# A change to a kernel

A Trainium2 kernel in raw Bass. Each change is traced through the code before it is run; then its result is given, and at the end why.

## The inputs

The reference program's inputs, by name, type and shape:

~~~text
r_x: float32 [1024, 2048]
ids: int32 [1024, 4]
tbl_0: float32 [1000, 4]
tbl_1: float32 [1000, 4]
tbl_2: float32 [10000, 4]
tbl_3: float32 [1000, 4]
W_top1: float32 [2560, 512]
b_top1: float32 [512]
W_top2: float32 [512, 256]
b_top2: float32 [256]
W_top3: float32 [256, 1]
L0_rec_er_W1: float32 [2048, 2048]
L0_rec_er_b1: float32 [2048]
L0_rec_er_g1: float32 [2048]
L0_rec_er_be1: float32 [2048]
L0_rec_er_W2: float32 [2048, 2048]
L0_rec_er_b2: float32 [2048]
L0_rec_ei_W1: float32 [2048, 2048]
L0_rec_ei_b1: float32 [2048]
L0_rec_ei_g1: float32 [2048]
L0_rec_ei_be1: float32 [2048]
L0_rec_ei_W2: float32 [2048, 2048]
L0_rec_ei_b2: float32 [2048]
L0_rec_Wq_r: float32 [512, 512]
L0_rec_bq_r: float32 [512]
L0_rec_Wq_i: float32 [512, 512]
L0_rec_bq_i: float32 [512]
L0_rec_Wk_r: float32 [512, 512]
L0_rec_bk_r: float32 [512]
L0_rec_Wk_i: float32 [512, 512]
L0_rec_bk_i: float32 [512]
L0_rec_Wv_r: float32 [512, 512]
L0_rec_bv_r: float32 [512]
L0_rec_Wv_i: float32 [512, 512]
L0_rec_bv_i: float32 [512]
L0_rec_Wo_r: float32 [512, 512]
L0_rec_bo_r: float32 [512]
L0_rec_Wo_i: float32 [512, 512]
L0_rec_bo_i: float32 [512]
L0_rec_int_Wr: float32 [4, 512, 512]
L0_rec_int_Wi: float32 [4, 512, 512]
L0_rec_meas_Mr: float32 [512, 512]
L0_rec_meas_Mi: float32 [512, 512]
L0_rec_post_W: float32 [512, 512]
L0_rec_post_b: float32 [512]
L0_rec_post_g: float32 [512]
L0_rec_post_be: float32 [512]
~~~

## The kernel

This version passes the check below. Parts that the changes do not touch are left out, as marked.

~~~python
from contextlib import ExitStack
import concourse.bass as bass
from concourse import mybir
ALU = mybir.AluOpType
ACT = mybir.ActivationFunctionType
AX = mybir.AxisListType
F32 = mybir.dt.float32
F32R = mybir.dt.float32r
BF16 = mybir.dt.bfloat16
I32 = mybir.dt.int32
P = 128
BATCH = 1024
IN = 2048
HID = 2048
D = 512
N = 4
H = 8
HD = D // H
TOP1 = 512
TOP2 = 256
NT = BATCH // P
HALF = BATCH // 2
# ... lines 23 to 30 stand in the diff
KT = IN // P
DT = D // P
UNIT = KT * P
QC = UNIT // 4
EPS_LN = 1e-5
EPS_MAG = 1e-8
PHASES = [
    dict(kind="G1", job=0),
    dict(kind="TX", half=0, merge=0),
    dict(kind="G1", job=1, ln=0),
    dict(kind="G2", job=0, merge=1, load_x=1),
    dict(kind="G1", job=2, ln=1),
    dict(kind="G2", job=1, merge=2),
    dict(kind="G1", job=3, ln=2),
    dict(kind="G2", job=2, merge=3, normalize=3),
    dict(kind="TX", half=1, ln=3),
    dict(kind="G2", job=3),
# ... lines 48 to 117 left out
    out["ring_r"] = sb("ring_r", [P, RING, UNIT])
# ... lines 119 to 124 left out
    out["pb"] = sb("pb", [P, 6 * CH])
    out["x_t"] = sb("x_t", [P, DT, P])
    out["pair_zero"] = sb("pair_zero", [P, 6, D], BF16)
    out["ta"] = sb("ta", [P, D])
# ... lines 129 to 132 left out
    out["sup"] = sb("sup", [P, 2, D])
    out["small"] = sb("small", [P, 8])
# ... lines 135 to 142 left out
    out["x1"] = sb("x1", [P, TOP1])
    out["rows"] = sb("rows_sb", [P, 3 * D])
    return out
def encode(nc, ctx, place, dram, common, att, loaded):
    if True:
        def sb(name, shape, dt=F32):
            return place.enter_context(nc.sbuf_tensor(name, shape, dt))
        def sem(name):
            return ctx.enter_context(nc.semaphore(name))
# ... lines 152 to 154 left out
        with ExitStack() as same:
            early_split = same.enter_context(nc.sbuf_tensor("early_split", [P, 2, 3072], F32))
            early_sum = same.enter_context(nc.sbuf_tensor("early_sum", [P, 2, 3072], F32))
# ... lines 158 to 171 left out
        bank = [place.enter_context(nc.psum_tensor(f"bank{i}", [P, 512], F32)) for i in range(8)]
# ... lines 173 to 246 left out
        def qkv_slot(e):
            at = raw[:, 8 * e:8 * e + 6, :].rearrange("p a c -> p (a c)")
            return at[:, 0:UNIT // 2], at[:, UNIT // 2:UNIT], at[:, UNIT:3 * UNIT // 2], at[:, UNIT // 2:3 * UNIT // 2]
        def split_at(k):
            at = early_split[:, k % 2, :]
            return at[:, 0:1024], at[:, 1024:2048], at[:, 2048:3072], at[:, 1024:3072]
        def sum_at(k):
            at = early_sum[:, k % 2, :]
# ... lines 255 to 260 left out
        def load_early(sp, k):
# ... lines 262 to 266 left out
            if (name, a) == ("wmeas", 2):
                sp.wait_ge(sum_stored[h], 16)
                src = dram["wsum"][N, :, 1024 * h:1024 * h + 1024]
            else:
                src = half_of((WO if name == "wo" else MEAS) + a, h)
            sp.dma_start(split_at(k)[0], src).then_inc(split_loaded[k % 2], 16)
# ... lines 273 to 293 left out
        def sync(sp):
            sp.dma_start(w_raw[:, 0, 0:QC], dram["w1r"][0, :, 0:QC]).then_inc(w_piece, 16)
            for q in range(4):
                if q < 2:
                    for c in range(2):
                        at = slice(4 * q + 2 * c, 4 * q + 2 * c + 2)
                        sp.dma_start(raw[:, at, :], dram["x"][0, :, at, :]).then_inc(x0_loaded[2 * q + c], 16)
                        if c == 0:
                            first_quarter(sp, q)
                else:
                    first_quarter(sp, q)
                    at = slice(4 * q, 4 * q + 4)
                    sp.dma_start(raw[:, at, :], dram["x"][0, :, at, :]).then_inc(x0_loaded[q + 2], 16)
            sp.dma_start(vecs[:, :, :], dram["vecs"]).then_inc(vecs_loaded, 16)
            for ph in PHASES:
                name = "wtx" if ph["kind"] == "TX" else ("w1" if ph["kind"] == "G1" else "w2") + "ri"[ph["job"] % 2]
                def load(i, e, first, last, ph=ph, name=name):
# ... lines 311 to 315 left out
                    src = dram[name]
                    m = 2 * i + e
                    src = src[m, :, :] if isinstance(m, int) else src[bass.ds(m, 1), :, :].rearrange("a p c -> p (a c)")
                    sp.dma_start(w_raw[:, e, :], src).then_inc(w_loaded[e], 16)
# ... lines 320 to 329 left out
                    if splits(ph, i):
# ... lines 331 to 333 left out
                        src = dram["ws2"]
                        src = src[i, :, half] if isinstance(i, int) else \
                            src[bass.ds(i, 1), :, half].rearrange("a p c -> p (a c)")
                        sp.dma_start(qkv_slot(e)[0], src).then_inc(split_loaded[e], 16)
# ... lines 338 to 360 left out
                    if ph is PHASES[0] and 2 * i + e >= KT - 2 * LATE:
                        t, z = divmod(2 * i + e - (KT - 2 * LATE), 2)
                        sp.wait_ge(xl_ready, KT)
                        at = HT - LATE + t
                        sp.dma_start(dram["late_x"][t, z].rearrange("p (k c) -> p k c", k=KT),
                                     (x_hi, x_lo)[z][:, :, at * P:(at + 1) * P].bitcast(F32)).then_inc(late_x_stored, 16)
# ... lines 367 to 375 left out
        def scalar(act):
            def tx_out(ph, tiles):
                for bt in tiles:
# ... lines 379 to 383 left out
                    act.copy(stage[:, slot, :], tx_banks[ph["half"]][bt][:, :]).then_inc(acc_evacuated, 1)
                    act.wait_ge(acc_evacuated, ph["acc"] + bt + 1)
                    act.dma_start(dram["t1x"][HT * ph["half"] + bt], stage[:, slot, :]).then_inc(stored[slot], 16)
            def split_first(q, units=(0, 1)):
                for u in units:
# ... lines 389 to 397 left out
                    act.copy(w_hi[:, k % 4, :], w_raw[:, u, q * QC:(q + 1) * QC]).then_inc(wh_ready, 1)
            def split_w(slot, u_base, i, q):
# ... lines 400 to 402 left out
                act.copy(w_hi[:, q, :], w_raw[:, slot, q * QC:(q + 1) * QC]).then_inc(wh_ready, 1)
# ... lines 404 to 409 left out
            def hi_tile(t, c, odd):
                act.wait_ge(ln_gelu, c + 1)
                act.copy(slab(h_hi, t), gelu_bank[odd][:, :]).then_inc(ln_hi, 1)
# ... lines 413 to 416 left out
            act.copy(x_stage[:, 0:1], eps[:, :]).then_inc(consts, 1)
            split_first(0, (0,))
            for kt in range(KT):
                if kt in x0_piece:
                    act.wait_ge(x0_loaded[x0_piece[kt]], 16)
                act.copy(x_hi[:, kt, :], raw[:, kt, :]).then_inc(xh_ready, 1)
# ... lines 423 to 425 left out
            for ph in PHASES:
                ln, merge_of = ph.get("ln"), ph.get("merge")
                def step(i, e, first, last, ph=ph, ln=ln, merge_of=merge_of):
# ... lines 429 to 461 left out
                    if ph.get("load_x"):
# ... lines 463 to 466 left out
                        act.copy(slab(x_hi, m), x_stage[:, :]).then_inc(xh_ready, 1)
# ... lines 468 to 476 left out
                    if ph["kind"] == "G1":
# ... lines 478 to 487 left out
                        act.activation(sq_bank[:, :], dev[:, :], ACT.Square).then_inc(sq_ready, 1)
                        if early(ph, i, e) is not None:
# ... lines 490 to 493 left out
                            act.copy(split_at(k)[1].bitcast(F32R), split_at(k)[0]).then_inc(split_hi, 1)
                    else:
# ... lines 496 to 511 left out
                        if splits(ph, i):
                            src, to_hi, _, _ = qkv_slot(e)
# ... lines 514 to 516 left out
                            act.copy(to_hi.bitcast(F32R), src).then_inc(split_hi, 1)
# ... lines 518 to 520 left out
        def vector(dve):
# ... lines 522 to 530 left out
            def lo_x(i, src, c):
                dve.wait_ge(xh_ready, c + 1)
                dve.tensor_tensor(slab(x_lo, i), src, slab(x_hi, i), ALU.subtract).then_inc(xl_ready, 1)
            def merge_lanes(job, parts=range(4)):
                if 0 in parts:
                    dve.wait_ge(stat_done, KT * (job + 1))
                    link(dve.tensor_tensor(dev[:, :], lane_sum[:, :], lane_sum[:, :], ALU.mult))
                    dve.scalar_tensor_tensor(lane_sum[:, :], lane_sum[:, :], 1.0 / KT, raw[:, 0, :], ALU.mult,
                                             ALU.add).then_inc(lane_mean_ready, 1)
# ... lines 540 to 544 left out
                if 2 in parts:
                    link(dve.tensor_tensor(dev[:, :], dev[:, :], dev[:, :], ALU.mult))
                    dve.scalar_tensor_tensor(lane_sq[:, :], lane_sq[:, :], 1.0 / KT, dev[:, :], ALU.mult,
                                             ALU.add).then_inc(lane_var_ready, 1)
# ... lines 549 to 573 left out
            for ph in PHASES:
                ln, merge_of = ph.get("ln"), ph.get("merge")
                def step(i, e, first, last, ph=ph, ln=ln, merge_of=merge_of):
# ... lines 577 to 611 left out
                    if ph["kind"] == "G2":
                        dve.wait_ge(s_hi_made, 2 * i + (KT * ph["job"] + e + 1))
                        dve.scalar_tensor_tensor(stage[:, 1, :], bank[e][:, :], col(B2, ph["job"] % 2, m),
                                                 stage[:, 0, :], ALU.add, ALU.subtract).then_inc(acc_evacuated, 1)
                        if splits(ph, i):
                            src, to_hi, to_lo, _ = qkv_slot(e)
                            dve.wait_ge(split_hi, 2 * i + (EARLY_JOBS + e + 1))
                            dve.tensor_tensor(to_lo, src, to_hi, ALU.subtract).then_inc(split_lo, 1)
                    if spread:
                        merge_lanes(merge_of, [1] if e == 0 else [3])
                    if ph["kind"] == "G1":
# ... lines 623 to 629 left out
                        dve.tensor_tensor(lane_sq[:, :], lane_sq[:, :], sq_bank[:, :], ALU.add).then_inc(stat_done, 1)
                        if early(ph, i, e) is not None:
# ... lines 632 to 635 left out
                            dve.tensor_tensor(sum_at(k)[2], sum_at(k)[0], sum_at(k)[1], ALU.add).then_inc(sum_made, 1)
# ... lines 637 to 726 left out
def blend_units(i):
    inter, tail = i < NT, 2 <= i < NT + 2
    def meas(k):
        return [("meas", k, e) for e in range(2)] if tail else []
    def late(group):
        return [("tx", m, z) for m, z in LATE_UNITS[i - 2][group] if (i - 2, m, z) not in STAY] if i >= NT else []
    out = late(0)
    if inter:
        out += [("o", 0, 0), ("o", 0, 1)]
    out += meas(0) + meas(1)
    if inter:
        out += [("o", 1, 0), ("o", 1, 1)]
    out += meas(2)
    if inter:
        out += [("int", 0, 0), ("int", 1, 0), ("int", 0, 1), ("sum", 0, 0), ("int", 1, 1)]
    out += late(1)
    if i == NT + 1:
        out += [("top2", 0, 1)]
    out += late(2)
    if tail:
        out += [("post", 0, 0)]
    if i == NT + 1:
        out += late(3) + late(4)
# ... lines 750 to 753 left out
    if i == NT:
        out += late(3)
# ... lines 756 to 762 left out
def mix(nc, ctx, dram, common, att, blend, loaded, ends):
    if True:
        def sem(name):
            return ctx.enter_context(nc.semaphore("m_" + name))
# ... lines 767 to 770 left out
        bank = [ctx.enter_context(nc.psum_tensor(f"bank2_{i}", [P, 512], F32)) for i in range(8)]
        names = """consts2 ident_made neg_made gathered
            proj_done proj_free score_done score_free scored mag_ready exp_in exp_ready att_done
            t_done t_copied t_lo dve
            o_half o_done a_ready as_ready int_a rr_ready int_c int_done ri_ready
# ... lines 776 to 787 stand in the diff
            return bank[f % 3]
        def score_bank(f):
            return bank[3 + f % 4]
# ... lines 791 to 796 left out
        def ring_at(i, kind, a=0, b=0):
            k = PLACE[(i, kind, a, b)]
            return k % RING, 16 * (k // RING + 1)
        def released(i, kind, a, b):
            if kind == "meas":
                return [(S["meas_done"], 3 * (i - 2) + a + 1)]
            if kind == "o":
                return [(S["o_done"], 8 * i + 4 * (a + 1)) if b else (S["o_half"], 2 * i + a + 1)]
# ... lines 805 to 811 stand in the diff
        pb, x_t, pair_zero, sup, ta, small = (blend[k] for k in ("pb", "x_t", "pair_zero", "sup", "ta", "small"))
        y_all, ri_sb, work_b, pa, sup_t = (blend[k] for k in ("y_all", "ri", "work", "pa", "sup_t"))
        tb_low, rr_low, a_late = blend["tb_low"], blend["rr_low"], blend["a_late"]
        tb, x1, rows = (blend[k] for k in ("tb", "x1", "rows"))
        diag_last = a_t[:, 0].rearrange("p k d -> p (k d)").rearrange("p (i j c) -> p i j c", i=N, j=N)
# ... lines 817 to 827 stand in the diff
            return bank[3] if t == NT - 2 else bank[6]
        def topz_bank(t):
            return bank[3] if t == NT - 2 else bank[5]
        def top2_bank(t):
            return bank[2] if t == NT - 2 else bank[4]
        post_b, b_top1, b_top2, w3 = rows[:, 0:512], rows[:, 512:1024], rows[:, 1024:1280], rows[:, 1280:1536]
        def sync(sp):
# ... lines 835 to 841 left out
            def load_wo(part, e):
                sp.dma_start(wo[part][e][:, :], dram["wo"][part, e]).then_inc(wo_loaded[part][e], 16)
# ... lines 844 to 847 left out
            def load_stay(at):
                m, z = next(u[1:] for u, place in STAY.items() if place == at)
                sp.dma_start(stay_place(at), dram["wtx_words"][m, z]).then_inc(stay_loaded(at)[0], 16)
            def load_late_x(late):
                for z in range(2):
# ... lines 853 to 870 stand in the diff
                    sp.wait_ge(S["proj_done"], FILLS * (NT - 1) + 16)
                else:
# ... lines 873 to 880 left out
                elif kind == "meas":
                    sp.dma_start(ring_r[:, slot, :], dram["wmeas"][a, b]).then_inc(ring_loaded[slot], 16)
                elif kind == "tx":
                    sp.dma_start(ring_r[:, slot, :], dram["wtx_words"][a, b]).then_inc(ring_loaded[slot], 16)
                elif kind == "sum":
                    sp.dma_start(ring_f[:, slot, :], dram["wsum"][a]).then_inc(ring_loaded[slot], 16)
                else:
                    unit = {"int": INT + 2 * a + b, "post": POST, "topz": TOPZ, "top2": TOP2W}[kind]
                    size = DT * TOP2 if kind == "top2" else UNIT
# ... lines 890 to 893 left out
                if (kind, a, b) == ("meas", 1, 1) and i < NT:
                    if i > 2:
                        sp.wait_ge(S["h1_ready"], i - 2)
                    sp.dma_start(x1[:, :], dram["t1x"][ORDER[i - 2]]).then_inc(S["x1_loaded"], 16)
# ... lines 898 to 940 left out
            sp.dma_start(rows[:, :], dram["rows"]).then_inc(S["rows_loaded"], 16)
# ... lines 942 to 944 left out
            sp.dma_start(dram["out"], y_all[:, :]).then_inc(S["y_stored"], 16)
            sp.wait_ge(S["y_stored"], 16)
        def gpsimd(pool):
# ... lines 948 to 959 left out
            pool.wait_ge(S["sup_made"], 2 * (NT - 1))
            pool.wait_ge(S["squared"], N * (NT - 1))
            pool.memset(ones_last, 1.0).then_inc(S["diag_made"], 1)
        def scalar(act):
# ... lines 964 to 968 left out
            def evacuate(t, ft, idx):
# ... lines 970 to 973 left out
                src = fill_bank(f)
# ... lines 975 to 994 left out
            def evacuate_v(t, idx):
# ... lines 996 to 1000 left out
                act.copy(v_sb[:, n, part, :], fill_bank(f)[:, :]).then_inc(S["proj_free"], 1)
# ... lines 1002 to 1030 left out
            def copy_real(i, n):
                g = N * i + n
                act.wait_ge(S["int_a"], g + 1)
# ... lines 1034 to 1042 stand in the diff
            def unit_vectors(t):
                act.wait_ge(S["n2_ready"], t + 1)
                act.activation(work_b[:, 2048:4096], work_b[:, 0:2048], ACT.Abs_reciprocal_sqrt).then_inc(S["y_ready"], 1)
                act.wait_ge(S["y_ready"], t + 1)
                act.activation(pa[:, :], work_b[:, 2048:4096], ACT.Square).then_inc(S["ysq_ready"], 1)
            def sup_high(t, part):
                act.wait_ge(S["sup_transposed"], t + 1)
                if t:
# ... lines 1051 to 1057 stand in the diff
                    act.wait_ge(S["z_transposed"], t)
                elif t:
                    act.wait_ge(S["h1_transposed"], t)
                act.copy(tb[:, :], bank[6][:, :]).then_inc(S["sup_re"], 1)
            def diagonals():
                act.wait_ge(S["int_done"], N * NT)
                for i in range(N):
                    for j in range(N):
                        act.activation(diag_last[:, i, j, :], ident[:, :], ACT.Identity,
                                       scale=strength[:, NT - 1, i, j:j + 1]).then_inc(S["diag_made"], 1)
            def sup_sum_high(t):
                act.wait_ge(S["sup_sum"], t + 1)
# ... lines 1070 to 1076 stand in the diff
                act.copy(ta[:, :], bank[4][:, :]).then_inc(S["meas_re"], 1)
            def tail_squares(t):
                if t == NT - 1:
                    act.activation(small[:, 5:6], eps2[:, :], ACT.Sqrt)
                act.wait_ge(S["meas_parts"], t + 1)
                act.activation(tb[:, :], tb[:, :], ACT.Square).then_inc(S["meas_sq"], 1)
                if t == NT - 1:
                    act.wait_ge(S["meas_parts"], t + 2)
                act.activation(ta[:, :], ta[:, :], ACT.Square).then_inc(S["meas_sq"], 1)
            def tail_amplitude(t):
                act.wait_ge(S["amp_sq_ready"], t + 1)
                act.wait_ge(S["norm_ready"], t + 1)
                act.activation(tb[:, :], ta[:, :], ACT.Sqrt, scale=small[:, 6:7]).then_inc(S["amp_ready"], 1)
            def tail_amp_t(t):
                act.wait_ge(S["amp_transposed"], t + 1)
                act.copy(x_t[:, :, :].rearrange("p k c -> p (k c)"), bank[6][:, :]).then_inc(S["amp_t_ready"], 1)
            def tail_var(t):
                act.wait_ge(S["mean2_ready"], t + 1)
                act.activation(tb[:, :], ta[:, :], ACT.Square, bias=small[:, 2:3],
                               accum_out=small[:, 1:2]).then_inc(S["var2_ready"], 1)
            def tail_std(t):
                act.wait_ge(S["var2_ready"], t + 1)
                act.activation(small[:, 0:1], small[:, 1:2], ACT.Sqrt, bias=eps2[:, :],
                               scale=1.0 / D).then_inc(S["std2_ready"], 1)
# ... lines 1101 to 1105 left out
                       .then_inc(S["z_t_ready"], 1)
            def tail_h1_t(t):
                act.wait_ge(S["h1_transposed"], t + 1)
# ... lines 1109 to 1122 stand in the diff
                    unit_vectors(i - 1)
                if tail:
                    sup_sum_high(i - 2)
# ... lines 1126 to 1166 left out
                if i == 0:
                    turned(NT - 1, 7)
                if inter:
# ... lines 1170 to 1175 stand in the diff
        def vector(dve):
            class Steps:
                def __init__(self):
                    self.k = 0
                def step(self, ins):
                    self.k += 1
                    ins.then_inc(S["dve"], 1)
                    return self.k
                def wait(self, k):
                    if k:
                        dve.wait_ge(S["dve"], k)
            c = Steps()
            def extract(t, ft):
                for pair in range(2):
# ... lines 1190 to 1199 left out
                    for f, g, tmp in made:
                        dve.wait_ge(S["score_free"], f + 1)
                        c.step(dve.tensor_reduce(sc[:, ft, g].rearrange("p h k m -> p (h k m)"), tmp, AX.X, ALU.add))
            def softmax(t):
# ... lines 1204 to 1210 left out
                dve.scalar_tensor_tensor(work[:, 0:128], work[:, 0:128], EPS_MAG, work[:, 128:256], ALU.add,
                                         ALU.add).then_inc(S["scored"], 1)
# ... lines 1213 to 1218 left out
                a = c.step(dve.tensor_reduce(mx[:, :], mag, AX.X, ALU.add))
                c.wait(a)
                a = c.step(dve.reciprocal(mx[:, :], mx[:, :]))
# ... lines 1222 to 1224 left out
                for g in range(N):
                    for n in range(N):
                        src, dst = slice(n * 32, n * 32 + 32), slice(g * 32, g * 32 + 32)
                        a = c.step(dve.tensor_tensor(
                            w_att[dst, n, :, :].rearrange("p m (f h) -> p f h m", f=DT), mag_g[src, :, g],
# ... lines 1230 to 1288 left out
            def sum_parts(i, mt):
                dve.wait_ge(S["a_ready"], 8 * i + DT + mt + 1)
                dve.tensor_tensor(a_t[:, 2, mt, :], a_t[:, 0, mt, :], a_t[:, 1, mt, :], ALU.add)\
# ... lines 1292 to 1311 left out
            def sup_sum(t):
                dve.wait_ge(S["sup_lo_ready"], 3 * t + 2)
                dve.wait_ge(S["sup_re"], t + 1)
                dve.tensor_tensor(tb[:, :], tb[:, :], bank[7][:, :], ALU.add).then_inc(S["sup_sum"], 1)
# ... lines 1316 to 1319 left out
            def tail_parts(t):
                dve.wait_ge(S["meas_re"], t + 1)
                dve.wait_ge(S["meas_done"], 3 * t + 3)
                if t == NT - 1:
                    dve.tensor_tensor(tb[:, :], ta[:, :], bank[5][:, :], ALU.subtract).then_inc(S["meas_parts"], 1)
                    dve.wait_ge(S["meas_parts"], t + 1)
                else:
                    a = c.step(dve.tensor_tensor(tb[:, :], ta[:, :], bank[5][:, :], ALU.subtract))
                    c.wait(a)
                a = c.step(dve.tensor_tensor(ta[:, :], bank[6][:, :], ta[:, :], ALU.subtract))
                c.wait(a)
                dve.tensor_tensor(ta[:, :], ta[:, :], bank[5][:, :], ALU.subtract).then_inc(S["meas_parts"], 1)
            def tail_amp_sq(t):
                dve.wait_ge(S["meas_sq"], 2 * t + 2)
                dve.tensor_tensor(ta[:, :], ta[:, :], tb[:, :], ALU.add).then_inc(S["amp_sq_ready"], 1)
            def tail_x1(t):
                late = t - (NT - LATE)
# ... lines 1337 to 1343 stand in the diff
                dve.tensor_tensor(x1[:, :], x1[:, :] if late < 0 else bank[late][:, :], b_top1, ALU.add)\
                   .then_inc(S["x1_biased"], 1)
            def tail_mean(t):
                dve.wait_ge(S["post_done"], t + 1)
                a = c.step(dve.scalar_tensor_tensor(ta[:, :], bank[4][:, :], 1.0, post_b, ALU.mult, ALU.add,
                                                    accum_out=small[:, 7:8]))
                c.wait(a)
                dve.tensor_scalar(small[:, 2:3], small[:, 7:8], -1.0 / D, None,
                                  ALU.mult).then_inc(S["mean2_ready"], 1)
            def tail_z(t):
                dve.wait_ge(S["std2_ready"], t + 1)
                a = c.step(dve.reciprocal(small[:, 1:2], small[:, 0:1]))
                c.wait(a)
                dve.tensor_scalar(tb[:, :], ta[:, :], small[:, 2:3], small[:, 1:2], ALU.add, ALU.mult)\
                   .then_inc(S["z_ready"], 1)
            def tail_h1(t):
                dve.wait_ge(S["topz_done"], t + 1)
                dve.wait_ge(S["x1_biased"], t + 1)
                h1 = x1 if t == NT - 2 else tb
                a = c.step(dve.tensor_tensor(h1[:, :], topz_bank(t)[:, :], x1[:, :], ALU.add))
                c.wait(a)
# ... lines 1365 to 1371 stand in the diff
                a = c.step(dve.tensor_tensor(at[:, 0:TOP2], src[:, 0:TOP2], b_top2, ALU.add))
                c.wait(a)
                dve.scalar_tensor_tensor(at[:, TOP2:2 * TOP2], at[:, 0:TOP2], 0.0, w3, ALU.max, ALU.mult,
                                         accum_out=y_all[:, t:t + 1]).then_inc(S["y_done"], 1)
            t0, t1 = work_b[:, 0:2048], work_b[:, 2048:4096]
            newton = [0]
            def squares_sum(t):
                if t == 0:
                    dve.wait_ge(S["gathered"], 16 * NT * N)
                if t == NT - 1:
                    dve.wait_ge(S["squared"], N * t + 2)
                    c.step(dve.scalar_tensor_tensor(t0[:, 0:2 * D], t0[:, 0:2 * D], TINY, t1[:, 0:2 * D], ALU.max, ALU.add))
                    dve.wait_ge(S["squared"], N * t + N)
                    dve.scalar_tensor_tensor(t0[:, 2 * D:4 * D], t0[:, 2 * D:4 * D], TINY, t1[:, 2 * D:4 * D], ALU.max,
                                             ALU.add).then_inc(S["n2_ready"], 1)
                    return
                dve.wait_ge(S["squared"], N * t + N)
                dve.scalar_tensor_tensor(t0, t0, TINY, t1, ALU.max, ALU.add).then_inc(S["n2_ready"], 1)
            def zeros(t):
# ... lines 1391 to 1395 left out
                for f, k, apart in PAIRS:
                    c.step(dve.tensor_tensor(pair_zero[:, f:f + k, :], zero[:, 0:k, :], zero[:, apart:apart + k, :],
                                             ALU.add))
# ... lines 1399 to 1413 left out
            yy = pb[:, :].rearrange("p (j d) -> p j d", j=6)
            w = pb[:, 0:N * CH].rearrange("p (j d) -> p j d", j=N)
# ... lines 1416 to 1432 left out
            def pairs_last(e, between=None):
# ... lines 1434 to 1436 left out
                dve.tensor_tensor(x, x, pair_zero[:, :, cs], ALU.add).then_inc(S["xx_made"], 1)
            def superpose_last(e):
                cs = slice(e * CH, (e + 1) * CH)
                out = prod_last.rearrange("p (r j d) -> p r j d", r=2, j=N)
                dve.wait_ge(S["pair_w_made"], 2 * e + 2)
                c.wait(c.k)
                if e:
                    dve.wait_ge(S["sup_made"], 2 * (NT - 1) + 1)
                for pair in range(2):
                    js = slice(2 * pair, 2 * pair + 2)
                    for part in range(2):
                        ins = dve.tensor_tensor(out[:, part, js, :], ri_sb[:, (NT - 1) % 2, part, js, cs],
                                                bank[w_banks[e][pair]][:, :].rearrange("p (j d) -> p j d", j=2), ALU.mult)
                        a = c.step(ins)
                    if e == 0 and pair == 0:
                        c.wait(a)
                        dve.sem_inc(S["w_free"], 1)
                c.wait(a)
                a = c.step(dve.tensor_tensor(out[:, :, 0:2, :], out[:, :, 0:2, :], out[:, :, 2:4, :], ALU.add))
# ... lines 1456 to 1458 left out
                dve.tensor_tensor(sup[:, :, cs], out[:, :, 0, :], out[:, :, 1, :], ALU.add).then_inc(S["sup_made"], 1)
                dve.wait_ge(S["sup_made"], 2 * (NT - 1) + e + 1)
            def pair_weights(t):
                c.wait(c.k)
                last = {}
                for step in range(3):
                    for j in range(N):
# ... lines 1466 to 1468 left out
                        if step == 0:
                            ins = dve.tensor_scalar(w[:, j, :], f, s_ij, strength[:, t, j, j:j + 1], ALU.mult, ALU.add)
                        else:
                            c.wait(last[j])
                            ins = dve.scalar_tensor_tensor(w[:, j, :], f, s_ij, w[:, j, :], ALU.mult, ALU.add)
                        last[j] = c.step(ins)
                c.wait(last[3])
            def superpose(t, e):
# ... lines 1477 to 1481 left out
                a = c.step(dve.tensor_tensor(prod[:, :, 0:2, :], prod[:, :, 0:2, :], prod[:, :, 2:4, :], ALU.add))
# ... lines 1483 to 1485 left out
                dve.tensor_tensor(sup[:, :, cs], prod[:, :, 0, :], prod[:, :, 1, :], ALU.add).then_inc(S["sup_made"], 1)
                dve.wait_ge(S["sup_made"], 2 * t + e + 1)
            def norm(t):
                for part in range(2):
                    a = c.step(dve.scalar_tensor_tensor(t1[:, part * D:(part + 1) * D], sup[:, part, :], 1.0,
                                                        sup[:, part, :], ALU.mult, ALU.mult,
                                                        accum_out=small[:, 3 + part:4 + part]))
                c.wait(a)
                a = c.step(dve.scalar_tensor_tensor(small[:, 4:5], small[:, 3:4], EPS_MAG, small[:, 4:5], ALU.add,
                                                    ALU.add))
                if t:
# ... lines 1497 to 1502 stand in the diff
                    attend(NT - 1, 0, (1,))
                    turned(NT - 1, 0)
# ... lines 1505 to 1513 left out
                if ended:
                    tail_y(i - 3)
# ... lines 1516 to 1560 left out
                if tail:
                    tail_h1(i - 2)
                if i == 0:
# ... lines 1564 to 1570 stand in the diff
                if i == 1:
                    norm(i - 1)
            t = NT - 1
            squares_sum(t)
# ... lines 1575 to 1582 stand in the diff
            tail_parts(t - 1)
            phases(t, 2)
            tail_amp_sq(t - 1)
            pairs_last(0)
# ... lines 1587 to 1592 stand in the diff
            sup_sum(t)
            tail_x1(t - 1)
            tail_h1(t - 1)
# ... lines 1596 to 1599 left out
            tail_y(t - 1)
# ... lines 1601 to 1604 left out
            tail_y(t)
        def tensor(pe):
            def transposes(out, src, name):
                for k in range(DT):
                    ins = pe.transpose(out[:, k * P:(k + 1) * P], src[:, k * P:(k + 1) * P], ident[:, :])
# ... lines 1610 to 1615 left out
            def project(t, ft, idx):
# ... lines 1617 to 1622 left out
                elif f < 2:
# ... lines 1624 to 1697 left out
            def project_out(i, part, e):
                o = unit(i, "o", part, e, True).rearrange("p (j k c) -> p j k c", j=2, k=2).bitcast(F32R)
                if i == 0:
                    pe.wait_ge(wo_loaded[part][e], 16)
# ... lines 1702 to 1744 left out
            def sup_transpose(t):
                pe.wait_ge(S["sup_made"], 2 * t + 2)
# ... lines 1747 to 1753 left out
                transposes(bank[6], sup[:, 0, :], None)
                transposes(bank[7], sup[:, 1, :], "sup_transposed")
            def measure(t, k):
                if k == 0 and t == NT - 1:
                    pe.wait_ge(S["mean2_ready"], t)
                elif k == 0 and t:
                    pe.wait_ge(S["top2_ready"], t)
# ... lines 1761 to 1765 left out
                for e in range(2):
                    w = unit(t + 2, "meas", k, e, True).rearrange("p (j k c) -> p j k c", j=2, k=2).bitcast(F32R)
# ... lines 1768 to 1772 left out
            def weigh_last(e, pairs):
                x = xx_last[e].rearrange("p (j d) -> p j d", j=6)
                pe.wait_ge(S["xx_made"], e + 1)
                if (e, pairs[0]) == (1, 1):
                    pe.wait_ge(S["w_free"], 1)
                for pair in pairs:
                    for j in (2 * pair, 2 * pair + 1):
                        out = bank[w_banks[e][pair]][:, j % 2 * CH:(j % 2 + 1) * CH]
# ... lines 1781 to 1787 left out
                    mm.then_inc(S["pair_w_made"], 1)
            def weigh_own(e, pair):
                pe.wait_ge(S["diag_made"], 1 + N * N)
                pe.wait_ge(S["ri_ready"], N * NT)
                pe.matmul(bank[w_banks[e][pair]][:, 0:CH], diag_last[:, 2 * pair, 2 * pair, :], ones_last,
                          start=True, stop=False)
            def late_x(t, group):
                late = t - (NT - LATE)
                x = [wo[late][e][:, :].rearrange("p (k c) -> p k c", k=KT).bitcast(F32R) for e in range(2)]
                for m, z in LATE_UNITS[t][group]:
                    at = LATE_AT[(t, m, z)]
                    if (t, m, z) in STAY:
                        place = STAY[(t, m, z)]
                        pe.wait_ge(*stay_loaded(place))
                        w = stay_place(place)
                    else:
                        w = unit(t + 2, "tx", m, z, True)
                    w = w.rearrange("p (k c) -> p k c", k=4).bitcast(F32R)
# ... lines 1806 to 1812 stand in the diff
                            mm = pe.matmul(bank[late][:, :], x[e][:, 4 * m + kt, :], w[:, kt, :],
                                           start=at + kt + e == 0, stop=(at, kt, e) == (7, 3, 1 - z))
                    mm.then_inc(S["tx_done"], 1)
            def amp_transpose(t):
                pe.wait_ge(S["amp_ready"], t + 1)
# ... lines 1818 to 1825 left out
            def top1(t):
                w = tiles(unit(t + 2, "topz"))
                if t == NT - 2:
                    pe.wait_ge(S["sup_made"], 2 * (NT - 1) + 1)
# ... lines 1830 to 1833 left out
            def h1_transpose(t):
                pe.wait_ge(S["h1_ready"], t + 1)
                transposes(h1_bank(t), x1 if t == NT - 2 else tb, "h1_transposed")
            def top2(t):
                pe.wait_ge(S["h1_t_ready"], t + 1)
                w = unit(NT + 1, "top2", 0, 1) if t == NT - 2 else unit(t + 2, "top2")
                w = w[:, 0:DT * TOP2].rearrange("p (k c) -> p k c", k=DT)
                product_of(top2_bank(t)[:, 0:TOP2], lambda kt: x_t[:, kt, :], lambda kt: w[:, kt, :], "top2_done")
            for i in range(NT + 2):
                inter, tail = i < NT, i >= 2
                if inter:
                    project_out(i, 0, 0)
                    project_out(i, 0, 1)
                if i == 0:
# ... lines 1848 to 1855 stand in the diff
                if i == NT + 1:
                    h1_transpose(NT - 2)
# ... lines 1858 to 1870 left out
                    turn(NT - 1, 3)
                if inter:
# ... lines 1873 to 1878 stand in the diff
                    top2(NT - 2)
                if tail:
                    amp_transpose(i - 2)
# ... lines 1882 to 1885 left out
                if i >= NT:
                    late_x(i - 2, 2)
# ... lines 1888 to 1895 left out
                if i == NT + 1:
                    late_x(i - 2, 3)
# ... lines 1898 to 1917 left out
                if i == NT + 1:
                    late_x(i - 2, 4)
                if tail:
                    top1(i - 2)
                if i == NT:
                    late_x(i - 2, 3)
# ... lines 1924 to 1935 left out
def kernel(**inputs):
# ... lines 1937 to 1958 left out
    split = [qk_unit(ft) for ft in range(DT)] + [moving_unit(rec(n).T) for n in ("Wv_r", "Wv_i")]
# ... lines 1960 to 1982 left out
    dram = {k: nc.dram_tensor(k, v.shape, mybir.dt.from_np(v.dtype), kind="ExternalInput").ap()
            for k, v in arrays.items()}
    dram["s"] = nc.dram_tensor("s", (NT, 2, N, 2, P, 2 * 2 * P), F32, kind="Internal").ap()
    dram["wqkv"] = nc.dram_tensor("wqkv", (QKV_UNITS, 2, P, UNIT), F32, kind="Internal").ap()
    dram["wo"] = nc.dram_tensor("wo", (2, 2, P, UNIT), F32, kind="Internal").ap()
    dram["wmeas"] = nc.dram_tensor("wmeas", (3, 2, P, UNIT), F32, kind="Internal").ap()
    dram["wsum"] = nc.dram_tensor("wsum", (N + 1, P, UNIT), F32, kind="Internal").ap()
    dram["o"] = nc.dram_tensor("o", (NT, 2, 2, P, 2, DT // 2, D), F32, kind="Internal").ap()
    dram["late_x"] = nc.dram_tensor("late_x", (LATE, 2, P, KT * P), F32, kind="Internal").ap()
    dram["wtx_words"] = nc.dram_tensor("wtx_words", (4, 2, P, UNIT), F32, kind="Internal").ap()
    dram["t1x"] = nc.dram_tensor("t1x", (NT, P, TOP1), F32, kind="Internal").ap()
    dram["out"] = nc.dram_tensor("out", (P, NT), F32, kind="ExternalOutput").ap()
# ... lines 1995 to 2030 left out
~~~

## The check

Each version is built for the chip and then run in the instruction-level simulator with its race detector on. The run must end, and the outputs must be finite and agree with the reference within bounds. A version can fail by a data race, a semaphore race, a deadlock, NaN or inf, wrong values, a read of memory that it has not written, or a refusal by the build. The simulator fills memory that was never written with NaN and refuses most reads of bytes that still belong to an earlier tile. The race detector takes semaphore waits and drains, with what follows from them, as order. Queue order serves between TensorE's matmuls and transposes, except in the row-tile case below; on another engine it does not order a compute instruction's write after an earlier compute instruction's read, whatever the distance. It also counts as data races, when nothing orders them, two engines on one PSUM bank and 32-partition quadrant, reads included; two matmuls from different row tiles of one tiling mode into one bank and quadrant; and two Pool instructions in which different Q7 cores both read or both write the same 16 partitions, the cores being counted from each operand's start partition. A wait on an engine's compute instruction covers its earlier compute instructions. Most reads of SBUF or PSUM bytes last written under another tensor's name are refused, padding included.

## Change 1, to the kernel above

~~~diff
--- before.py
+++ after.py
@@ -23,8 +23,8 @@
 HT = HALF // P
 ORDER = (0, 1, 4, 5, 6, 7, 2, 3)
 LATE = 2
-LATE_UNITS = {NT - 2: ((), ((0, 0), (0, 1), (1, 0), (1, 1), (2, 0), (2, 1)), (), ((3, 1),), ((3, 0),)),
-              NT - 1: (((1, 0),), ((2, 0), (1, 1)), ((0, 1),), ((3, 0), (0, 0)), ((2, 1), (3, 1)))}
+LATE_UNITS = {NT - 2: (((1, 0), (2, 0)), ((0, 0), (0, 1), (1, 1), (2, 1)), (), ((3, 1),), ((3, 0),)),
+              NT - 1: (((1, 0), (2, 0)), ((1, 1), (2, 1)), ((0, 1),), ((3, 0), (0, 0)), ((3, 1),))}
 STAY = {(NT - 2, 1, 0): 1, (NT - 2, 2, 0): 2, (NT - 2, 3, 0): 0,
         (NT - 1, 1, 0): 1, (NT - 1, 2, 0): 2, (NT - 1, 3, 0): 0, (NT - 1, 1, 1): 3, (NT - 1, 2, 1): 4}
 LATE_AT = {(t, *u): k for t, groups in LATE_UNITS.items() for k, u in enumerate(sum(groups, ()))}
@@ -776,12 +776,12 @@
             squared n2_ready mask_made y_ready ysq_ready norm_ready sup_made sup_transposed sup_t_ready sup_lo_ready sup_re sup_sum sup_sum_t meas_done meas_re meas_parts meas_sq amp_sq_ready amp_ready
             amp_transposed amp_t_ready post_done mean2_ready var2_ready std2_ready z_ready
             z_transposed z_t_ready topz_done h1_ready h1_transposed h1_t_ready top2_done top2_ready y_done
-            diag_made xx_made pair_w_made w_free x1_loaded tx_done x1_biased rows_loaded y_stored""".split()
+            diag_made xx_made pair_w_made w_free norm_sums x1_loaded tx_done x1_biased rows_loaded y_stored""".split()
         S = {n: sem(n) for n in names}
         wo_loaded = [[sem(f"wo_loaded{part}{e}") for e in range(2)] for part in range(2)]
         o_stored = [sem(f"o_stored{k}") for k in range(2)]
         ring_loaded = [sem(f"ring_loaded{k}") for k in range(RING)]
-        late_w_loaded = [sem(f"late_w_loaded{k}") for k in range(3)]
+        late_w_loaded = [sem(f"late_w_loaded{k}") for k in range(2)]
         s_loaded, qk_loaded, v_loaded = loaded["s"], loaded["w_qk"], [sem(f"v_loaded{k}") for k in range(2)]
         FILLS, SCORES, TURNED = 24, 16, 8
         def fill_bank(f):
@@ -805,7 +805,7 @@
             if kind in ("int", "sum"):
                 return [(S["int_c" if kind == "sum" else ("int_a", "int_done")[b]], N * i + a + 1)]
             if kind == "tx":
-                return [(S["tx_done"], 8 * (i - NT) + LATE_AT[(i - 2, a, b)] + 1)]
+                return [(S["tx_done"], late_count(i - 2, LATE_AT[(i - 2, a, b)]))]
             return [(S[{"post": "post_done", "topz": "topz_done", "top2": "top2_done"}[kind]], i - 1 - b)]
         ring_f, ring_r, a_t, rr, zero = (blend[k] for k in ("ring_f", "ring_r", "a_t", "rr", "zero"))
         wo = blend["wo"]
@@ -817,11 +817,13 @@
         ri_free = ri_sb[:, NT % 2].rearrange("p r n d -> p (r n d)")
         xx_last = [work_b[:, 2048:2048 + 6 * CH], ri_free[:, 0:6 * CH]]
         ones_last, prod_last = ri_free[:, 6 * CH:7 * CH], ri_free[:, 8 * CH:16 * CH]
-        w_banks = [(2, 3), (1, 2)]
+        w_banks = [(2, 3), (5, 2)]
+        def late_count(t, at):
+            return at + 1 + (0 if at < 2 else 2) if t == NT - 2 else at + 1 + (2 if at < 2 else 8)
         def stay_place(at):
             return a_late[:, at, :] if at < 3 else wo[0][at - 3][:, :]
         def stay_loaded(at):
-            return (late_w_loaded[at], 16) if at < 3 else (wo_loaded[0][at - 3], 48)
+            return (wo_loaded[0][at - 3], 48) if at > 2 else (late_w_loaded[1], 32) if at else (late_w_loaded[0], 16)
         def out_bank(i, part, mt):
             return bank[4 + mt] if (i, part) == (1, 0) else bank[mt]
         def h1_bank(t):
@@ -853,18 +855,16 @@
                     sp.dma_start(wo[late][z][:, :], dram["late_x"][late, z]).then_inc(wo_loaded[late][z], 16)
             def load_unit(k):
                 i, kind, a, b = BLEND[k]
-                if (i, kind, a, b) == (NT, "tx", 1, 1):
+                if (i, kind, a, b) == (NT, "tx", 0, 0):
                     sp.wait_ge(S["int_done"], N * NT)
                     load_stay(1)
-                if (i, kind, a, b) == (NT, "tx", 2, 1):
                     load_stay(2)
-                if (i, kind, a, b) == (NT + 1, "meas", 1, 0):
                     load_late_x(1)
                 if (i, kind, a, b) == (NT + 1, "meas", 2, 0):
                     sp.wait_ge(S["pair_w_made"], 4)
                     load_stay(0)
                 if (i, kind, a, b) == (NT + 1, "top2", 0, 1):
-                    sp.wait_ge(S["tx_done"], 8)
+                    sp.wait_ge(S["tx_done"], late_count(NT - 2, 7))
                     load_stay(3)
                     load_stay(4)
                 if k < RING:
@@ -1034,9 +1034,16 @@
                 if g >= 2:
                     act.wait_ge(S["ri_ready"], g - 1)
                 act.copy(rr[:, n % 2, :], bank[2 * (n % 2)][:, :]).then_inc(S["rr_ready"], 1)
+            def norm_sums(t):
+                act.wait_ge(S["sup_made"], 2 * t + 2)
+                for part in range(2):
+                    act.activation(pb[:, part * D:(part + 1) * D], sup[:, part, :], ACT.Square,
+                                   accum_out=small[:, 3 + part:4 + part]).then_inc(S["norm_sums"], 1)
             def squares(t, n):
                 act.wait_ge(S["ri_ready"], N * t + n + 1)
-                if t:
+                if t == NT - 1:
+                    act.wait_ge(S["sup_made"], 2 * t)
+                elif t:
                     act.wait_ge(S["norm_ready"], t)
                 act.activation(work_b[:, :].rearrange("p (r n d) -> p r n d", r=2, n=N)[:, :, n, :],
                                ri_sb[:, t % 2, :, n, :], ACT.Square).then_inc(S["squared"], 1)
@@ -1051,7 +1058,7 @@
                     act.wait_ge(S["meas_done"], 3 * t)
                 act.copy(sup_t[:, part].rearrange("p k c -> p (k c)"), bank[6 + part][:, :])\
                    .then_inc(S["sup_t_ready"], 1)
-                if part == 0 and t < NT - 1:
+                if part == 0:
                     sup_real(t)
             def sup_real(t):
                 if t == NT - 1:
@@ -1070,7 +1077,7 @@
                 act.copy(sup_t[:, 2].rearrange("p k c -> p (k c)"), tb[:, :]).then_inc(S["sup_sum_t"], 1)
             def tail_first(t):
                 act.wait_ge(S["meas_done"], 3 * t + 1)
-                if t == NT - 1:
+                if t >= NT - 2:
                     act.wait_ge(S["z_ready"], t)
                 elif t:
                     act.wait_ge(S["y_done"], t)
@@ -1109,14 +1116,12 @@
                 act.copy(x_t[:, :, :].rearrange("p k c -> p (k c)"), h1_bank(t)[:, :]).then_inc(S["h1_t_ready"], 1)
             def tail_top2(t):
                 act.wait_ge(S["top2_done"], t + 1)
-                act.copy(ta[:, 0:TOP2], bank[4][:, 0:TOP2]).then_inc(S["top2_ready"], 1)
+                act.copy((x1 if t == NT - 3 else ta)[:, 0:TOP2], bank[4][:, 0:TOP2]).then_inc(S["top2_ready"], 1)
             for i in range(NT + 2):
                 inter, over, tail = i < NT, 1 <= i <= NT, i >= 2
                 if tail:
                     sup_high(i - 2, 0)
                     sup_high(i - 2, 1)
-                if i == NT + 1:
-                    sup_real(NT - 1)
                 if 3 <= i <= NT:
                     tail_top2(i - 3)
                 if over:
@@ -1170,6 +1175,8 @@
                     copy_real(i, 3)
                 if tail and i != NT:
                     tail_h1_t(i - 2)
+                if i == NT - 1:
+                    norm_sums(NT - 2)
                 if inter:
                     for n in range(N):
                         squares(i, n)
@@ -1337,7 +1344,7 @@
                 if late < 0:
                     dve.wait_ge(S["x1_loaded"], 16 * t + 16)
                 else:
-                    dve.wait_ge(S["tx_done"], 8 * late + 8)
+                    dve.wait_ge(S["tx_done"], late_count(t, 7))
                     dve.wait_ge(S["h1_ready"], t)
                 if t == 0:
                     dve.wait_ge(S["rows_loaded"], 16)
@@ -1365,7 +1372,7 @@
                 dve.tensor_scalar(h1[:, :], h1[:, :], 0.0, None, ALU.max).then_inc(S["h1_ready"], 1)
             def tail_y(t):
                 late = t >= NT - 2
-                src, at = (top2_bank(t), pb) if late else (ta, ta)
+                src, at = (top2_bank(t), pb) if late else (x1, x1) if t == NT - 3 else (ta, ta)
                 dve.wait_ge(S["top2_done" if late else "top2_ready"], t + 1)
                 if late:
                     c.wait(c.k)
@@ -1497,6 +1504,13 @@
                     dve.wait_ge(S["amp_ready"], t)
                 c.wait(a)
                 dve.reciprocal(small[:, 6:7], small[:, 4:5]).then_inc(S["norm_ready"], 1)
+            def norm_end(t):
+                dve.wait_ge(S["norm_sums"], 2)
+                a = c.step(dve.scalar_tensor_tensor(small[:, 4:5], small[:, 3:4], EPS_MAG, small[:, 4:5], ALU.add,
+                                                    ALU.add))
+                dve.wait_ge(S["amp_ready"], t)
+                c.wait(a)
+                dve.reciprocal(small[:, 6:7], small[:, 4:5]).then_inc(S["norm_ready"], 1)
             for i in range(NT):
                 over, tail, ended = i >= 1, i >= 2, i >= 3
                 if i == 0:
@@ -1564,7 +1578,7 @@
                     turned(NT - 1, 7)
                 if over:
                     superpose(i - 1, 1)
-                if i > 1:
+                if 1 < i < NT - 1:
                     norm(i - 1)
                 cross(i, 3)
                 parts(i, 3)
@@ -1575,8 +1589,8 @@
             sup_low(t - 1, 0)
             sup_low(t - 1, 1)
             sup_sum(t - 1)
-            tail_y(t - 2)
             zeros(t)
+            norm_end(t - 1)
             sup_sum_low(t - 1)
             phases(t, 0)
             phases(t, 1)
@@ -1587,6 +1601,7 @@
             pairs_last(1, lambda: tail_mean(t - 1))
             tail_z(t - 1)
             superpose_last(0)
+            tail_y(t - 2)
             superpose_last(1)
             sup_low(t, 0)
             sup_low(t, 1)
@@ -1806,7 +1821,6 @@
                     if at == 0:
                         for half in range(2):
                             pe.wait_ge(wo_loaded[late][half], 32)
-                    if at == 0 and late == 0:
                         pe.wait_ge(S["ri_ready"], N * NT - 1)
                     for kt in range(4):
                         for e in range(2 - z):
@@ -1848,8 +1862,6 @@
                     turn(NT - 1, 0)
                 if i == NT + 1:
                     late_x(NT - 2, 4)
-                if i >= NT:
-                    late_x(i - 2, 0)
                 if tail:
                     measure(i - 2, 0)
                     measure(i - 2, 1)
@@ -1873,6 +1885,9 @@
                     product_real(i, 1)
                     product_imag(i, 0)
                     product_sums(i, 0)
+                if i == NT:
+                    late_x(NT - 2, 0)
+                    late_x(NT - 1, 0)
                 if i >= NT:
                     late_x(i - 2, 1)
                 if i == NT + 1:
~~~

### Trace

1. Inventory of the diff, in order.
- `LATE_UNITS`: units are regrouped. Both tiles now start with (1,0),(2,0).
- Names: `norm_sums` is added, and `late_w_loaded` shrinks to 2 semaphores.
- `released` for "tx" uses `late_count`.
- `w_banks[1]` goes from (1,2) to (5,2). `stay_loaded` puts places 1 and 2 on one semaphore at 32.
- `load_unit`: stays 1, 2 and `load_late_x(1)` move to unit (NT,tx,0,0). Stays 3, 4 wait on `late_count(NT-2,7)`.
- ACT: `norm_sums` is new (pb, sup, small[3:5]), and `squares(NT-1)` waits on `sup_made`. `sup_real(7)` moves between the two `sup_high(7)` parts. `tail_first(6)` waits on `z_ready`, and `tail_top2(5)` writes x1.
- DVE: `tail_x1` count, `tail_y(5)` on x1 and later, `norm_end` replaces `norm(6)`.
- PE: every late start waits for `ri_ready` 31, and group 0 of both tiles moves after the measures of i=8.

2. Do the `tx_done` numbers follow PE order?
- i=8: `late_x(6,0)` gives 1,2, `late_x(7,0)` gives 3,4, `late_x(6,1)` has four units for 5..8, and group 3 gives 9.
- i=9: `late_x(6,4)` gives 10, then tile 7 gives 11,12 (group 1), 13, 14,15, and 16.
- `late_count(6,at)` is 1,2,5..10, and `late_count(7,at)` is 3,4,11..16. The numbers agree. `tail_x1` waits for 10 and 16.

3. Flags and ring order. The start needs at+kt+e==0, in bank 0 or 1. Stop for tile 6 is at=7, unit (3,0), e=1. For tile 7 it is unit (3,1), e=0. Both are the last matmuls. With STAY removed, the i=8 ring units are still (0,0),(0,1),(1,1),(2,1),(3,1). Those of i=9 are (0,1),(0,0),(3,1), as before, so `PLACE` does not shift.

4. Shared semaphore for stays 1 and 2: two DMAs add 16 each, and the only waited value is 32. The Trainium skill (DMA page) warns that two DMAs in flight on one semaphore make intermediate counts meaningless. Here only the full sum is used. Place 0 waits for 16 on its own semaphore.

5. Can moving the `int_done` 32 wait to (NT,tx,0,0) deadlock? All int and sum units of i=7 stand earlier in BLEND, so PE can finish them. PE reaches `late_x(7,0)` after `measure(6)`, whose six units precede that load. wo[1] gets 32 there, and its project_out readers precede `int_done`. Stay 4 is needed earlier for (2,1), in group 1. That group already waited for stay 3 at the same load point, with `tx_done` 10 reached by `late_x(6,4)` at the head of i=9. No cycle arises.

6. Is the place of stay 2 free that early? The allocation of `a_late` is left out. If it lies over `a_t`, row 2 is read by `product_sums(7,3)`, which may follow the imag product counted by `int_done`. Before this point sp has also passed the release wait of unit index 5-RING relative to i=8. With RING 5 that is meas(0,0) of i=8, `meas_done` 19, later on PE than the products of i=7. With RING 6 it is the last unit of i=7. A larger RING is unlikely beside the printed buffers, but its value is not printed. This stays a residual risk.

7. Bank 1: tile 7 now accumulates from i=8 to i=9. The old user was `w_banks[1][0]`, now moved to bank 5. The blend's products use the low banks by parity (`bank[2 * (n % 2)]`). `ri_ready` 31 means n=2 of tile 7 was read, which frees the even pair, and the wait is now in both late starts.

8. Bank 5: `measure(6)` writes it, and `tail_parts(6)` reads it. `weigh_last(1)` waits for `xx_made` 2. DVE issues `pairs_last(1)` after `tail_amp_sq(6)`, which waits for `meas_sq` 14, behind `meas_parts` 7. Those reads are therefore finished. topz(6) uses bank 3, and topz(7) and measure(7) come after `sup_made` 16. `weigh_own(1,0)`, if called, waits only for `diag_made` 17 and `ri_ready` 32. Its call site is left out. After `amp_transpose(6)`, which needs `amp_ready` 7, it would be covered. Earlier it would collide. The printed lines do not decide this.

9. `norm_sums(6)` on ACT waits for `sup_made` 14. That increment follows the DVE reads of w in pb, and a wait covers earlier instructions. pb has 6*CH=1536 columns (prod_last ending at 16*CH=4096 gives CH=256), and 1024 are written. small[3:5] was last read by `norm(5)`, earlier on DVE. `norm_end` waits for `norm_sums` 2 before `pairs_last(0)` can rewrite pb and before `superpose_last` rewrites sup. small[6] is guarded by `amp_ready` 6. `norm(7)` later writes small[3:5], and the `sup_made` waits of `superpose_last` cover the reciprocal of `norm_end`. The value has the same formula.

10. Does `squares(7)` lose a guard? It used `norm_ready` 7 against t1 scratch. `norm(6)` no longer writes t1, and `sup_made` 14 covers the earlier DVE users of work_b. ACT issues `norm_sums` before `squares(7)`, and DVE reaches `superpose(6,1)` without needing those squares. `norm_ready` 7 then comes from `norm_end`, ahead of `tail_amp_sq(6)`, so `tail_amplitude(6)` can run.

11. x1 for tile 5: the DMA at i=7 is the last, since it needs i<NT. `tail_h1(5)` reads x1 and puts h1 in tb. `tail_top2(5)` waits for `top2_done` 6, behind that read. DVE `tail_y(5)` waits for `top2_ready` 6 and works in x1, both halves written before use. `tail_x1(6)` writes x1 later. Between them `superpose_last(1)` waits for `sup_made` 16, which covers `tail_y(5)`. No printed instruction needs `y_done` 6 earlier, as `tail_first(6)` no longer does.

12. ta: `tail_first(6)` waits for `z_ready` 6, so `tail_z(5)` has read ta. `tail_y(4)` was already ordered, because `tail_first(5)` waits for `y_done` 5. Bank 4 is protected by measure's `top2_ready` 6.

13. `sup_real(7)` reads bank 6 before the second `sup_high(7)` part. It waits for `z_transposed` 7, and z of tile 6 feeds `top1(6)` at the end of i=8. The measures of tile 7 come afterwards. Its tb guard is the same line as before, and tiles below 7 already used this order.

14. Weighing: counts, flags, ring order and moved waits all close. The riskiest new access is the weighting in bank 5, closed for `weigh_last` by `xx_made` 2 behind `meas_sq` 14. The unseen `weigh_own` site and the stay 2 place remain, and either would show as a data race. A pass is the more likely outcome.

Verdict before the run: it passes the check (chance of passing: 76 in 100).

### Result

The version passed the check.

## Why change 1 passed

A near version failed with a data race:

~~~text
RaceCondition: Single-core race (core 0)
WRITE(ring_r) without proper synchronization with prior op WRITE(ring_r) that updates m_ring_loaded2 to 512, but this WRITE only waited on m_ring_loaded2 >= 496. Both are SDMA packets (numbered per (queue, engine) ring, over the whole run, in the order their producers registered them): prior is packets on HWDGE queue of SP (qSPDynamicHW) engines 0,1,2,3,4,5,6,7,8,9,10,11,12,13,14,15 (#590 on engine 0); current is packets on HWDGE queue of SP (qSPDynamicHW) engines 0,1,2,3,4,5,6,7,8,9,10,11,12,13,14,15 (#596 on engine 0): same ring (engine 0), but no packet from #590 up to (not including) #596  [cut]
[cut]
~~~

From that version to this one:

~~~diff
--- before.py
+++ after.py
@@ -806,5 +806,5 @@
                 return [(S["int_c" if kind == "sum" else ("int_a", "int_done")[b]], N * i + a + 1)]
             if kind == "tx":
-                return [(S["tx_done"], 8 * (i - NT) + LATE_AT[(i - 2, a, b)] + 1)]
+                return [(S["tx_done"], late_count(i - 2, LATE_AT[(i - 2, a, b)]))]
             return [(S[{"post": "post_done", "topz": "topz_done", "top2": "top2_done"}[kind]], i - 1 - b)]
         ring_f, ring_r, a_t, rr, zero = (blend[k] for k in ("ring_f", "ring_r", "a_t", "rr", "zero"))
@@ -819,4 +819,6 @@
         ones_last, prod_last = ri_free[:, 6 * CH:7 * CH], ri_free[:, 8 * CH:16 * CH]
         w_banks = [(2, 3), (5, 2)]
+        def late_count(t, at):
+            return at + 1 + (0 if at < 2 else 2) if t == NT - 2 else at + 1 + (2 if at < 2 else 8)
         def stay_place(at):
             return a_late[:, at, :] if at < 3 else wo[0][at - 3][:, :]
@@ -863,5 +865,5 @@
                     load_stay(0)
                 if (i, kind, a, b) == (NT + 1, "top2", 0, 1):
-                    sp.wait_ge(S["tx_done"], 8)
+                    sp.wait_ge(S["tx_done"], late_count(NT - 2, 7))
                     load_stay(3)
                     load_stay(4)
@@ -1343,5 +1345,5 @@
                     dve.wait_ge(S["x1_loaded"], 16 * t + 16)
                 else:
-                    dve.wait_ge(S["tx_done"], 8 * late + 8)
+                    dve.wait_ge(S["tx_done"], late_count(t, 7))
                     dve.wait_ge(S["h1_ready"], t)
                 if t == 0:
~~~

The riskiest point is the meaning of a `tx_done` value once PE interleaves the two late tiles. PE now issues group 0 of tile 6 (counts 1, 2), then group 0 of tile 7 (3, 4), then the rest of tile 6 (5 to 10) and of tile 7 (11 to 16). `late_count` gives exactly these values.

The near version kept `8 * (i - NT) + LATE_AT[(i - 2, a, b)] + 1`. For tile 6's ring units (0,0), (0,1), (1,1), (2,1), (3,1) it waits for 3 to 7, while their own increments are 5 to 9. Each slot is thus released two units early: value 3 is reached by tile 7's first unit, before PE need have waited for the load of (0,0).

That fits the message: a `ring_r` load had behind it only `m_ring_loaded2 >= 496`, while the prior load into that slot takes it to 512. The units are not named; the prior one is likely one of these five. The rule, from the message, is that a rewrite must be ordered after the earlier write's completion. The DMA page agrees that only the full semaphore increment shows that data has landed.

The repair also puts `late_count` into two further waits: `load_stay(3)` and `load_stay(4)` overwrite wo[0], and `tail_x1(6)` reads bank 0. Both waited for 8 and now wait for 10, the last unit of tile 6. No message shows a failure at those two.

The trace in hindsight. Step 2 decided it: it counted PE's increments in issue order and matched them to `late_count`, though it did not say that the old formula would release slots two units early.



Step 6 guessed at RING and at where `a_late` lies. Step 8 left open the unseen call of `weigh_own`, and step 13 rested partly on the unprinted place of tile 6's z transpose. Step 9 relied on the partly unprinted `superpose`. The clean run shows no race at these points in the simulator, but does not show which left-out line orders them; on a chip, not run.

To carry over. When a change interleaves two groups of work that increment one semaphore, recount the value after each unit in the new issue order, and compare it with every wait computed from the old numbering, slot releases included.
